# A change to a kernel

A Trainium2 kernel in Tile for eight cores. Each change is traced through the code before it is run; then its result is given, and at the end why.

## The inputs

From the reference program:

~~~python
kernel_name = 'mk_adaln_d1_jaxref_r8_ce9e51'
~~~

The reference program's inputs, by name, type and shape, before any split over the cores:

~~~text
L0_attn_x: bfloat16 [8, 512, 128]
L0_attn_W_in: bfloat16 [256, 128]
L0_attn_W_state: bfloat16 [128, 128]
L0_attn_W_dt: bfloat16 [128, 128]
L0_attn_b_dt: bfloat16 [128]
L0_attn_A_log: bfloat16 [128]
L0_attn_W_C: bfloat16 [128, 128]
L0_attn_D: bfloat16 [128]
L0_attn_W_out: bfloat16 [128, 128]
L0_ffn_Wq: bfloat16 [128, 128]
L0_ffn_bq: bfloat16 [128]
L0_ffn_Wk: bfloat16 [128, 128]
L0_ffn_bk: bfloat16 [128]
L0_ffn_Wv: bfloat16 [128, 128]
L0_ffn_bv: bfloat16 [128]
L0_ffn_Wo: bfloat16 [128, 128]
L0_ffn_bo: bfloat16 [128]
L0_ffn_Wg: bfloat16 [128, 8]
L0_ffn_bg: bfloat16 [8]
L0_ffn_W1: bfloat16 [8, 128, 512]
L0_ffn_b1: bfloat16 [8, 512]
L0_ffn_W2: bfloat16 [8, 512, 128]
L0_ffn_b2: bfloat16 [8, 128]
L0_ffn_g1: bfloat16 [128]
L0_ffn_be1: bfloat16 [128]
L0_ffn_g2: bfloat16 [128]
L0_ffn_be2: bfloat16 [128]
L0_c: bfloat16 [8, 128]
L0_wmod: bfloat16 [128, 768]
~~~

## The kernel

This version passes the check below.

~~~python
import numpy as np
import ml_dtypes
from concourse import mybir
import concourse.bass as bass
from concourse.libnrt import PhysicalAddress, logical_to_physical_core_id
from concourse.replica_groups import get_dma_mask_from_physical
BF = mybir.dt.bfloat16
F32 = mybir.dt.float32
I32 = mybir.dt.int32
AX = mybir.AxisListType
ACT = mybir.ActivationFunctionType
ALU = mybir.AluOpType
PE_, ACT_, DVE_ = mybir.EngineType.PE, mybir.EngineType.Activation, mybir.EngineType.DVE
PSUM = bass.MemoryType.PSUM
def input_shard_spec():
    all8 = ("core_a", "core_b", "hbm")
    return {"L0_attn_x": (all8, None, None), "L0_c": (all8, None)}
def _consts():
    ident = np.eye(128, dtype=np.float32)
    hm = (np.arange(128)[:, None] % 32 // 8 == np.arange(4)[None, :]).astype(np.float32)
    sw = np.eye(128, dtype=np.float32)[np.arange(128) ^ 4]
    h16 = (np.arange(128)[:, None] // 8 == np.arange(16)[None, :]).astype(np.float32)
    last = (np.arange(128) == 127).astype(np.float32)[:, None]
    c1 = np.eye(128, dtype=np.float32)
    c1[127, :] = -1.0
    c1[:, 127] = 0.0
    c = np.arange(512)
    tok = (c // 256) * 256 + 2 * (c % 128) + (c % 256) // 128
    i = np.arange(128) % 8
    inv = (1.0 / 10000.0 ** (np.arange(0, 8, 2, dtype=np.float32) / 8)).astype(np.float32)
    ang = tok[None, :].astype(np.float32) * inv[i % 4][:, None]
    cos = np.cos(ang)
    sin = np.sin(ang) * np.where(i < 4, -1.0, 1.0)[:, None]
    guard = np.concatenate([h16 @ h16.T, np.ones((128, 128)), h16], axis=1)
    return (
        guard.astype(ml_dtypes.bfloat16),
        np.concatenate([ident, hm, 1.0 - last, last, c1, sw], axis=1).astype(ml_dtypes.bfloat16),
        np.stack([cos, sin], axis=1).reshape(128, 1024).astype(ml_dtypes.bfloat16),
    )
def kernel(tc, ins, outs):
    nc = tc.nc
    out = outs[0]
    I = ins
    EPS = 1e-5
    SAFE = 75.0
    SPMAX = float(np.log(np.expm1(10.0)))
    c_guard, c_small, c_rope = _consts()
    d_guard = nc.inline_tensor(c_guard, name="cst_guard")
    d_small = nc.inline_tensor(c_small, name="cst_small")
    d_rope = nc.inline_tensor(c_rope, name="cst_rope")
    with (
        tc.sbuf_pool(name="w", bufs=1) as wp,
        tc.sbuf_pool(name="pp", bufs=14) as pp,
        tc.sbuf_pool(name="hp", bufs=3) as hp,
        tc.psum_pool(name="big", bufs=3) as big,
        tc.psum_pool(name="av", bufs=1) as avp,
        tc.psum_pool(name="ms", bufs=1) as ms,
    ):
        def W(shape, dt, name):
            return wp.tile(shape, dt, name=name)
        def chain(shape, dt, name, h):
            return (avp, ms)[h].tile(shape, dt, name=name, tag=("av", "m")[h])
        x_sb = W([128, 2, 2, 128], BF, "x_sb")
        xv = I["L0_attn_x"][0].rearrange("(h p t) d -> p h t d", h=2, p=128)
        cs = W([128, 390], BF, "cs")
        win = W([128, 2, 128], BF, "win")
        wraw = W([128, 3, 128], BF, "wraw")
        wout = W([128, 128], BF, "wout")
        wmod = W([128, 768], BF, "wmod")
        rows = [W([3, 128], BF, "rowsA"), W([4, 128], BF, "rowsB"), W([4, 128], BF, "rowsC")]
        ccol = W([128, 1], BF, "ccol")
        nc.sync.dma_start(x_sb[:, 0], xv[:, 0])
        nc.scalar.dma_start(ccol[:], I["L0_c"][:, :].rearrange("o d -> d o"))
        nc.scalar.dma_start(cs[:], d_small[:, :])
        nc.scalar.preload_act_table_set("natural_log_exp_and_others")
        nc.sync.dma_start(wmod[:], I["L0_wmod"][:, :])
        nc.sync.dma_start(wraw[:, 1], I["L0_attn_W_dt"][:, :])
        nc.sync.dma_start(win[:, 0], I["L0_attn_W_in"][0:128, :])
        nc.sync.dma_start(wraw[:, 0], I["L0_attn_W_state"][:, :])
        nc.sync.dma_start(win[:, 1], I["L0_attn_W_in"][128:256, :])
        nc.sync.dma_start(x_sb[:, 1], xv[:, 1])
        RN = [
            ["L0_attn_b_dt", "L0_attn_A_log", "L0_attn_D"],
            ["L0_ffn_bq", "L0_ffn_bk", "L0_ffn_bv", "L0_ffn_bo"],
            ["L0_ffn_g1", "L0_ffn_be1", "L0_ffn_g2", "L0_ffn_be2"],
        ]
        for k in (0, 2, 1):
            tile_, names = rows[k], RN[k]
            for r, nme in enumerate(names):
                nc.gpsimd.dma_start(tile_[r : r + 1, :], I[nme][:].unsqueeze(0))
        nc.sync.dma_start(wraw[:, 2], I["L0_attn_W_C"][:, :])
        nc.sync.dma_start(wout[:], I["L0_attn_W_out"][:, :])
        wqk = W([128, 2, 128], BF, "wqk")
        nc.sync.dma_start(wqk[:, 1], I["L0_ffn_Wk"][:, :])
        nc.sync.dma_start(wqk[:, 0], I["L0_ffn_Wq"][:, :])
        rope = W([128, 2, 512], BF, "rope")
        nc.sync.dma_start(rope[:], d_rope[:, :].rearrange("p (a b) -> p a b", a=2))
        wv = W([128, 128], BF, "wv")
        nc.sync.dma_start(wv[:], I["L0_ffn_Wv"][:, :])
        wo = W([128, 128], BF, "wo")
        nc.sync.dma_start(wo[:], I["L0_ffn_Wo"][:, :])
        wg = W([128, 8], BF, "wg")
        nc.sync.dma_start(wg[:], I["L0_ffn_Wg"][:, :])
        b2 = W([128, 128], BF, "b2")
        b1p = W([128, 8, 512], BF, "b1p")
        bgp = W([128, 8], BF, "bgp")
        nc.gpsimd.memset(b2[:], 0.0)
        nc.gpsimd.memset(bgp[:], 0.0)
        w1 = W([128, 8, 512], BF, "w1")
        w2 = W([128, 8, 4, 128], BF, "w2")
        for q in range(2):
            nc.sync.dma_start(w1[:, 4 * q : 4 * q + 4], I["L0_ffn_W1"][4 * q : 4 * q + 4].rearrange("e d f -> d e f"))
        ident = cs[:, 0:128]
        eps_t = W([128, 1], F32, "eps_t")
        nc.vector.memset(eps_t[:], EPS)
        euler = W([128, 2], F32, "euler")
        nc.gpsimd.memset(euler[:], float(np.e))
        mhalf = W([128, 2], F32, "mhalf")
        nc.vector.memset(mhalf[:], -0.5)
        nc.vector.memset(b1p[:, 0:7], 0.0)
        nc.gpsimd.memset(b1p[:, 7], 0.0)
        def ln_mv(src_aps, nm):
            n = len(src_aps)
            st = W([128, n, 6], F32, nm + "_st")
            mv = W([128, n, 2], F32, nm + "_mv")
            for t, s in enumerate(src_aps):
                nc.vector.bn_stats(st[:, t], s)
            for t in range(n):
                nc.vector.bn_aggr(mv[:, t], st[:, t])
            return mv
        def ln_rstd_act(mv, nm):
            n = mv.shape[1]
            r = W([128, n], F32, nm + "_r")
            lv = W([128, n], F32, nm + "_lv")
            nc.scalar.activation(lv[:], mv[:, :, 1], ACT.Ln, bias=eps_t[:])
            nc.scalar.activation(r[:], lv[:], ACT.Exp, scale=-0.5)
            return r
        def ln_rstd_pool(mv, nm):
            n = mv.shape[1]
            r = W([128, n], F32, nm + "_r")
            lv = W([128, n], F32, nm + "_lv")
            nc.vector.tensor_scalar(lv[:], mv[:, :, 1], EPS, None, ALU.add)
            nc.gpsimd.tensor_tensor(r[:], lv[:], mhalf[:, 0:n], ALU.pow)
            return r
        def ln_stats(src_aps, nm, pool_pow):
            mv = ln_mv(src_aps, nm)
            return mv, (ln_rstd_pool if pool_pow else ln_rstd_act)(mv, nm)
        def clampg(dst, src, n, nm):
            a = W([128, n], F32, nm + "_a")
            nc.vector.scalar_tensor_tensor(a[:], src, -1.0, src, ALU.mult, ALU.max)
            s = W([128, n], F32, nm + "_s")
            nc.vector.tensor_scalar(s[:], src, 0.0, 2.0, ALU.is_ge, ALU.mult)
            nc.vector.tensor_scalar(s[:], s[:], -1.0, None, ALU.add)
            nc.vector.scalar_tensor_tensor(dst, a[:], 0.25, s[:], ALU.max, ALU.mult)
        hT = W([128, 4, 128], BF, "hT")
        h2T = W([128, 4, 128], BF, "h2T")
        qT = W([128, 512], BF, "qT")
        kT = W([128, 512], BF, "kT")
        x2 = W([128, 4, 128], F32, "x2")
        hs = W([128, 512], BF, "hs")
        KM = [W([128, 4, 256], BF, f"KM{h}") for h in range(2)]
        vaug = W([128, 4, 16, 9], BF, "vaug")
        xn = W([128, 4, 128], BF, "xn")
        xn2 = W([128, 4, 128], BF, "xn2")
        sc = W([128, 1], BF, "sc")
        ce = W([128, 2], F32, "ce")
        mod = W([128, 6], F32, "mod")
        ca1 = W([128, 1], F32, "ca1")
        cb1 = W([128, 1], F32, "cb1")
        wT = W([128, 4, 128], BF, "wT")
        A = W([128, 2, 128], BF, "A")
        col = W([128, 11], F32, "col")
        c_bdt, c_alog, c_D, _, _, c_bv, c_bo, c_g1, c_be1, c_g2, c_be2 = [col[:, k : k + 1] for k in range(11)]
        colb = W([128, 3], BF, "colb")
        rt = W([128, 4], F32, "rt")
        nrate = W([128, 1], F32, "nrate")
        hmask = W([128, 6], F32, "hmask")
        woT = W([128, 2, 128], BF, "woT")
        ga = W([128, 1], F32, "ga")
        wos = W([128, 128], BF, "wos")
        wqr = W([128, 2, 128], BF, "wqr")
        MM = W([128, 128], BF, "MM")
        w1p = W([128, 8, 512], BF, "w1p")
        bqr = W([128, 2], F32, "bqr")
        V_ = nc.vector
        S_ = nc.scalar
        T_ = nc.tensor
        def bt(shape, dt, name):
            return big.tile(shape, dt, name=name, tag="b")
        def columns(k):
            n = (3, 4, 4)[k]
            c0 = (0, 3, 7)[k]
            colps = bt([128, n], BF, f"colps{k}")
            T_.transpose(colps[:], rows[k][:], ident[0:n, 0:n])
            V_.tensor_copy(col[:, c0 : c0 + n], colps[:])
            return colps
        def apply_ln(dst, src, mv, r, h):
            for t in range(2):
                V_.tensor_scalar(dst[:, 2 * h + t], src[t], mv[:, t, 0:1], r[:, t : t + 1], ALU.subtract, ALU.mult)
        def transpose2(src, name, h):
            tp = chain([128, 2, 128], BF, f"{name}{h}", h)
            for t in range(2):
                T_.transpose(tp[:, t], src[:, 2 * h + t], ident)
            return tp
        class Half:
            def __init__(self, h):
                self.h = h
                self.sl = slice(256 * h, 256 * h + 256)
            def w(self, nm, dt=F32):
                return W([128, 256], dt, f"{nm}{self.h}")
            def stats1(self):
                self.xs = [x_sb[:, self.h, t] for t in range(2)]
                self.mv = ln_mv(self.xs, f"ln1_{self.h}")
            def rstd1_ln(self):
                self.r = W([128, 2], F32, f"ln1_{self.h}_r")
                self.lv = W([128, 2], F32, f"ln1_{self.h}_lv")
                S_.activation(self.lv[:], self.mv[:, :, 1], ACT.Ln, bias=eps_t[:])
            def rstd1_exp(self):
                S_.activation(self.r[:], self.lv[:], ACT.Exp, scale=-0.5)
            def norm1(self):
                apply_ln(xn, self.xs, self.mv, self.r, self.h)
                self.tp = transpose2(xn, "tp", self.h)
            def modulate1(self):
                dst = hT[:, 2 * self.h : 2 * self.h + 2]
                if self.h == 0:
                    V_.tensor_scalar(dst, self.tp[:], ca1[:], mod[:, 0:1], ALU.mult, ALU.add)
                else:
                    S_.activation(dst, self.tp[:], ACT.Identity, bias=mod[:, 0:1], scale=ca1[:])
                self.pz = bt([128, 4, 256], F32, f"pz{self.h}")
            def mm(self, slot, w_):
                T_.matmul(self.pz[:, slot], lhsT=w_, rhs=hT[:, 2 * self.h : 2 * self.h + 2].rearrange("d t p -> d p t"), start=True, stop=True)
            def xd_(self):
                self.xd = self.w("xd")
                V_.tensor_scalar(self.xd[:], self.pz[:, 0], c_bdt, SPMAX, ALU.add, ALU.min)
            def gs_(self):
                self.gs = self.w("gs", BF)
                V_.tensor_scalar(self.gs[:], self.pz[:, 3], -40.0, None, ALU.max)
            def decay(self, between=None):
                xe = self.w("xe")
                S_.activation(xe[:], self.xd[:], ACT.Exp)
                S_.activation(self.xd[:], xe[:], ACT.Ln, bias=1.0)
                if between:
                    between()
                self.dc = self.w("dc")
                S_.activation(self.dc[:], self.xd[:], ACT.Exp, scale=nrate[:])
            def silu_act(self, k):
                if k == 0:
                    self.sx = [self.w("eg"), self.w("lg"), self.w("sg0", BF)]
                    S_.activation(self.sx[0][:], self.gs[:], ACT.Exp, scale=-1.0)
                elif k == 1:
                    S_.activation(self.sx[1][:], self.sx[0][:], ACT.Ln, bias=1.0)
                else:
                    S_.activation(self.sx[2][:], self.sx[1][:], ACT.Exp, scale=-1.0)
            def silu_mul(self):
                self.sg = self.w("sg", BF)
                V_.tensor_tensor(self.sg[:], self.sx[2][:], self.gs[:], ALU.mult)
            def nb_(self):
                self.nb = self.w("nb")
                V_.scalar_tensor_tensor(self.nb[:], self.dc[:], -1.0, self.pz[:, 2], ALU.add, ALU.mult)
            def scan(self):
                V_.tensor_tensor_scan(hs[:, self.sl], self.dc[:], self.nb[:], 0.0 if self.h == 0 else hs[:, 255:256], ALU.mult, ALU.subtract)
            def py_(self):
                self.py = chain([128, 256], F32, f"py{self.h}", self.h)
                T_.matmul(self.py[:], lhsT=wT[:, 3], rhs=hs[:, self.sl], start=True, stop=True)
            def out_z(self):
                self.z = self.w("z", BF)
                V_.tensor_tensor(self.z[:], self.sg[:], self.py[:], ALU.mult)
            def out_po(self):
                z = self.z
                po = chain([128, 2, 128], F32, f"po{self.h}", self.h)
                zv = z[:].rearrange("d (p t) -> d t p", t=2)
                for t in range(2):
                    T_.matmul(po[:, t], lhsT=hT[:, 2 * self.h + t], rhs=woT[:, 1], start=True, stop=False)
                    T_.matmul(po[:, t], lhsT=zv[:, t], rhs=woT[:, 0], start=False, stop=True)
                self.po = po
            def resid(self):
                h = self.h
                V_.tensor_tensor(x2[:, 2 * h : 2 * h + 2], self.po[:], x_sb[:, h], ALU.add)
                self.x2s = [x2[:, 2 * h + t] for t in range(2)]
                self.mv2 = ln_mv(self.x2s, f"ln2_{h}")
            def rstd2(self):
                self.r2 = (ln_rstd_pool if self.h else ln_rstd_act)(self.mv2, f"ln2_{self.h}")
            def norm2(self):
                h = self.h
                apply_ln(xn2, self.x2s, self.mv2, self.r2, h)
                self.tq = transpose2(xn2, "tq", h)
            def modulate2(self):
                h = self.h
                tq = self.tq
                V_.tensor_scalar(h2T[:, 2 * h : 2 * h + 2], tq[:], cb1[:], mod[:, 3:4], ALU.mult, ALU.add)
            def proj(self, j, pq):
                h2f = h2T[:, 2 * self.h : 2 * self.h + 2].rearrange("p a b -> p (a b)")
                for c, w_ in enumerate((wqk[:, j], wqr[:, j])):
                    T_.matmul(pq[c], lhsT=w_, rhs=h2f, start=True, stop=True)
                setattr(self, f"pq{j}", pq)
                setattr(self, f"e{j}", W([128, 2, 256], BF, f"e{self.h}{j}"))
                setattr(self, f"t{j}", W([128, 2, 256], BF, f"t12{self.h}{j}"))
            def pbias(self, j, c):
                return (col[:, 3 + j : 4 + j], bqr[:, j : j + 1])[c]
            def evac(self, j, c):
                S_.activation(getattr(self, f"e{j}")[:, c], getattr(self, f"pq{j}")[c], ACT.Identity, bias=self.pbias(j, c))
            def turn_sb(self, j, c0, c1):
                V_.tensor_tensor(getattr(self, f"t{j}")[:, c0:c1], getattr(self, f"e{j}")[:, c0:c1], rope[:, c0:c1, self.sl], ALU.mult)
            def turn_ps(self, j, c):
                V_.scalar_tensor_tensor(getattr(self, f"t{j}")[:, c], getattr(self, f"pq{j}")[c], self.pbias(j, c), rope[:, c, self.sl], ALU.add, ALU.mult)
            def turn_sum(self, j):
                t12 = getattr(self, f"t{j}")
                V_.tensor_tensor((qT, kT)[j][:, self.sl], t12[:, 0], t12[:, 1], ALU.add)
            def rotate(self, j):
                for c in range(2):
                    self.turn_ps(j, c)
                self.turn_sum(j)
        H0, H1 = Half(0), Half(1)
        cg = W([128, 272], BF, "cg")
        h16 = W([128, 16], F32, "h16")
        nc.gpsimd.memset(vaug[:], 1.0)
        nc.sync.dma_start(b1p[127:128], I["L0_ffn_b1"][:, :].unsqueeze(0))
        nc.sync.dma_start(b2[0:8, :], I["L0_ffn_b2"][:, :])
        nc.sync.dma_start(bgp[127:128, :], I["L0_ffn_bg"][:].unsqueeze(0))
        nc.sync.dma_start(cg[:], d_guard[:, :])
        for q in range(2):
            nc.sync.dma_start(w2[:, 4 * q : 4 * q + 4], I["L0_ffn_W2"][4 * q : 4 * q + 4].rearrange("e (c p) d -> p e c d", p=128))
        def front():
            H0.stats1()
            S_.activation(ce[:, 0:1], ccol[:], ACT.Exp, scale=-1.0)
            H0.rstd1_ln()
            H0.rstd1_exp()
            V_.tensor_scalar(ce[:, 1:2], ce[:, 0:1], 1.0, None, ALU.add)
            V_.reciprocal(ce[:, 1:2], ce[:, 1:2])
            V_.tensor_tensor(sc[:], ccol[:], ce[:, 1:2], ALU.mult)
            modps = bt([128, 6], F32, "modps")
            for j in range(6):
                T_.matmul(modps[:, j : j + 1], lhsT=wmod[:, 128 * j : 128 * j + 128], rhs=sc[:], start=True, stop=True)
            tps1 = bt([128, 128], BF, "tps1")
            T_.transpose(tps1[:], wraw[:, 1], ident)
            S_.copy(wT[:, 1], tps1[:])
            H0.norm1()
            V_.tensor_copy(mod[:], modps[:])
            V_.tensor_scalar(ca1[:], mod[:, 1:2], 1.0, None, ALU.add)
            H0.modulate1()
            gav = W([128, 2], F32, "gav")
            V_.scalar_tensor_tensor(gav[:, 0:1], mod[:, 2:3], -1.0, mod[:, 2:3], ALU.mult, ALU.max)
            V_.tensor_scalar(gav[:, 1:2], mod[:, 2:3], 0.0, 2.0, ALU.is_ge, ALU.mult)
            aps1 = bt([128, 128], F32, "aps1")
            T_.matmul(aps1[:], lhsT=win[:, 0], rhs=wT[:, 1], start=True, stop=True)
            S_.copy(A[:, 1], aps1[:])
            tps0 = bt([128, 128], BF, "tps0")
            T_.transpose(tps0[:], wraw[:, 0], ident)
            S_.copy(wT[:, 0], tps0[:])
            columns(0)
            V_.tensor_scalar(gav[:, 1:2], gav[:, 1:2], -1.0, None, ALU.add)
            V_.scalar_tensor_tensor(rt[:, 0:1], c_alog, -1.0, c_alog, ALU.mult, ALU.max)
            V_.tensor_scalar(rt[:, 2:3], c_alog, 0.0, 1e-4, ALU.max, ALU.add)
            V_.scalar_tensor_tensor(ga[:], gav[:, 0:1], 0.25, gav[:, 1:2], ALU.max, ALU.mult)
            H0.mm(0, A[:, 1])
            aps0 = bt([128, 128], F32, "aps0")
            T_.matmul(aps0[:], lhsT=win[:, 0], rhs=wT[:, 0], start=True, stop=True)
            S_.activation(rt[:, 1:2], rt[:, 0:1], ACT.Exp, scale=-1.0)
            S_.copy(A[:, 0], aps0[:])
            S_.activation(rt[:, 3:4], rt[:, 1:2], ACT.Ln, bias=1.0)
            tpg = bt([128, 128], BF, "tpg")
            T_.transpose(tpg[:], win[:, 1], ident)
            H0.xd_()
            V_.tensor_copy(wT[:, 2], tpg[:])
            V_.scalar_tensor_tensor(nrate[:], rt[:, 2:3], -1.0, rt[:, 3:4], ALU.mult, ALU.subtract)
            H0.mm(2, A[:, 0])
            H1.stats1()
            H0.decay(H1.rstd1_ln)
            H1.rstd1_exp()
            H0.mm(3, wT[:, 2])
            H0.gs_()
            V_.tensor_copy(hmask[:], cs[:, 128:134])
            tpc = bt([128, 128], BF, "tpc")
            T_.transpose(tpc[:], wraw[:, 2], ident)
            columns(2)
            V_.tensor_scalar(MM[:], cs[:, 134:262], c_g1, None, ALU.mult)
            V_.tensor_copy(wT[:, 3], tpc[:])
            V_.tensor_copy(MM[:, 127:128], c_be1)
            H0.nb_()
            V_.tensor_scalar(wos[:], wout[:], ga[:], None, ALU.mult)
            H0.scan()
            for k in range(3):
                H0.silu_act(k)
            d4 = wqr[:].rearrange("p a (h two f) -> p (a h) two f", two=2, f=4)
            s4 = wqk[:].rearrange("p a (h two f) -> p (a h) two f", two=2, f=4)
            nc.gpsimd.tensor_copy(d4[:, :, 0], s4[:, :, 1])
            nc.gpsimd.tensor_copy(d4[:, :, 1], s4[:, :, 0])
            wops = bt([128, 128], BF, "wops")
            T_.transpose(wops[:], wos[:], ident)
            S_.copy(woT[:, 0], wops[:])
            S_.activation(woT[:, 1], wops[:], ACT.Copy, scale=c_D)
            H0.py_()
            H0.silu_mul()
            H1.norm1()
            H1.modulate1()
            H0.out_z()
            colpsB = columns(1)
            V_.tensor_copy(colb[:], colpsB[:, 0:3])
            H0.out_po()
            V_.tensor_scalar(cb1[:], mod[:, 4:5], 1.0, None, ALU.add)
            H0.resid()
            H1.mm(0, A[:, 1])
            H1.mm(2, A[:, 0])
            H1.mm(3, wT[:, 2])
            bqps = chain([128, 2], F32, "bqps", 1)
            T_.matmul(bqps[:], lhsT=cs[:, 262:390], rhs=colb[:, 0:2], start=True, stop=True)
            wps = [bt([128, 512], F32, "wps"), chain([128, 512], F32, "wps", 1)]
            for e in range(2):
                T_.matmul(wps[e][:], lhsT=MM[:], rhs=w1[:, e], start=True, stop=True)
            H0.rstd2()
            V_.tensor_copy(bqr[:], bqps[:])
            H1.xd_()
            H0.norm2()
            H1.gs_()
            H1.decay()
            H0.modulate2()
            H0.proj(1, [bt([128, 256], F32, f"pk0{c}")[:] for c in range(2)])
            H0.proj(0, [chain([128, 256], F32, f"pq0{c}", c)[:] for c in range(2)])
            H1.nb_()
            V_.tensor_tensor(w1p[:, 0], wps[0][:], b1p[:, 0], ALU.add)
            S_.copy(w1p[:, 1], wps[1][:])
            nc.gpsimd.tensor_tensor(w1p[96:128, 1], w1p[96:128, 1], b1p[96:128, 1], ALU.add)
            H0.evac(1, 0)
            H0.evac(1, 1)
            H0.evac(0, 1)
            H0.turn_ps(0, 0)
            H0.turn_sb(1, 0, 2)
            H0.turn_sb(0, 1, 2)
            H0.turn_sum(1)
            H0.turn_sum(0)
            mask(0, 0)
            for k in range(3):
                H1.silu_act(k)
            H1.scan()
        def front_v(h):
            pv = chain([128, 2, 128], F32, f"pv{h}", 0)
            for t in range(2):
                nc.tensor.matmul(pv[:, t], lhsT=h2T[:, 2 * h + t], rhs=wv[:], start=True, stop=True)
            nc.vector.tensor_copy(vaug[:, 2 * h : 2 * h + 2, :, 0:8], pv[:].rearrange("p t (h d) -> p t h d", d=8))
        SCL = float(1.0 / np.sqrt(8.0))
        def mask(kh, hd):
            nc.vector.tensor_scalar(KM[kh][:, hd], kT[:, 256 * kh : 256 * kh + 256], hmask[:, hd : hd + 1], None, ALU.mult)
        def heads(i):
            return [4 * (2 * (i % 2) + a) + i // 2 for a in range(2)]
        def scores(qh, kh, j, between=None):
            S = [big.tile([128, 4, 256], F32, name="s", tag="b") for _ in range(2)]
            for k2 in range(2):
                for g in range(4):
                    r = slice(32 * g, 32 * g + 32)
                    nc.tensor.matmul(S[g // 2][:, 2 * (g % 2) + k2], lhsT=KM[kh][r, j, 128 * k2 : 128 * k2 + 128], rhs=qT[r, 256 * qh : 256 * qh + 256], start=True, stop=True)
            for b in range(2):
                P[(qh, kh, 2 * j + b)] = expo(S[b])
                if between and b == 0:
                    between()
        def expo(s):
            p = pp.tile([128, 4, 256], BF, name="p", tag="p")
            nc.scalar.activation(p[:], s[:], ACT.Exp, scale=SCL)
            return p
        P = {}
        av = [avp.tile([128, 2, 16, 9], F32, name=f"av{i}", tag="av") for i in range(2)]
        def avmm(qh, i, P):
            for a in range(2):
                for t in range(2):
                    for kt in range(4):
                        nc.tensor.matmul(
                            av[qh][:, t, heads(i)[a]],
                            lhsT=P[kt // 2][:, 2 * a + kt % 2, 128 * t : 128 * t + 128],
                            rhs=vaug[:, kt, heads(i)[a]],
                            start=(kt == 0),
                            stop=(kt == 3),
                        )
        x1T = W([128, 4, 128], BF, "x1T")
        acc = W([128, 4, 128], F32, "acc")
        comb = W([128, 4, 8], F32, "comb")
        ao = W([128, 4, 128], BF, "ao")
        aoT = W([128, 4, 128], BF, "aoT")
        x1n = W([128, 4, 128], BF, "x1n")
        bo2 = W([128, 1], F32, "bo2")
        h2b = W([128, 4, 128], BF, "h2b")
        MT = W([128, 128], BF, "MT")
        wgp = W([128, 8], BF, "wgp")
        G2 = W([128, 128], F32, "G2")
        B2 = W([128, 128], F32, "B2")
        pps = None
        def prep_post():
            nonlocal pps
            pps = chain([128, 137], F32, "pps", 0)
            nc.tensor.matmul(pps[:, 0:128], lhsT=MM[:], rhs=ident, start=True, stop=True)
            nc.tensor.matmul(pps[:, 128:136], lhsT=MM[:], rhs=wg[:], start=True, stop=True)
            nc.tensor.matmul(pps[:, 136:137], lhsT=wo[:], rhs=colb[:, 2:3], start=True, stop=True)
        def prep_post_evac():
            nc.vector.tensor_copy(MT[:], pps[:, 0:128])
            nc.vector.tensor_tensor(wgp[:], pps[:, 128:136], bgp[:], ALU.add)
            nc.vector.tensor_scalar(bo2[:], pps[:, 136:137], c_bo, None, ALU.add)
        def bias_residual(h):
            for t in (2 * h, 2 * h + 1):
                nc.gpsimd.tensor_scalar(h2b[:, t], h2T[:, t], bo2[:], None, ALU.add)
        def prep_w1(*es):
            wps = [chain([128, 512], F32, "wps", k) for k in range(len(es))]
            for w_, e in zip(wps, es):
                nc.tensor.matmul(w_[:], lhsT=MM[:], rhs=w1[:, e], start=True, stop=True)
            for w_, e in zip(wps, es):
                nc.vector.tensor_tensor(w1p[:, e], w_[:], b1p[:, e], ALU.add)
        def prep_w1_in(e, h):
            wps = chain([128, 512], F32, "wps", h)
            nc.tensor.matmul(wps[:], lhsT=MM[:], rhs=w1[:, e], start=True, stop=True)
            nc.vector.tensor_tensor(w1p[:, e], wps[:], b1p[:, e], ALU.add)
        def prep_w1_act(e):
            wps = bt([128, 512], F32, "wps")
            nc.tensor.matmul(wps[:], lhsT=MM[:], rhs=w1[:, e], start=True, stop=True)
            S_.copy(w1p[:, e], wps[:])
            nc.gpsimd.tensor_tensor(w1p[96:128, e], w1p[96:128, e], b1p[96:128, e], ALU.add)
        gbr = W([128, 3, 128], F32, "gbr")
        def tail_rows():
            scb = W([128, 128], BF, "scb")
            nc.gpsimd.tensor_copy(scb[:], sc[:].to_broadcast([128, 128]))
            g2b = W([128, 2, 128], BF, "g2b")
            nc.gpsimd.tensor_copy(g2b[:, 0], c_g2.to_broadcast([128, 128]))
            nc.gpsimd.tensor_copy(g2b[:, 1], c_be2.to_broadcast([128, 128]))
            gbp = avp.tile([128, 3, 128], F32, name="gbp", tag="av")
            nc.tensor.matmul(gbp[:, 0], lhsT=scb[:], rhs=wmod[:, 640:768], start=True, stop=True)
            nc.tensor.matmul(gbp[:, 1], lhsT=g2b[:, 0], rhs=ident, start=True, stop=True)
            nc.tensor.matmul(gbp[:, 2], lhsT=g2b[:, 1], rhs=ident, start=True, stop=True)
            return gbp
        def tail_scale():
            gbc = W([128, 128], F32, "gbc")
            clampg(gbc[:], gbr[:, 0], 128, "gb")
            nc.gpsimd.tensor_tensor(G2[:], gbc[:], gbr[:, 1], ALU.mult)
            nc.gpsimd.tensor_tensor(B2[:], gbc[:], gbr[:, 2], ALU.mult)
            for t in range(4):
                nc.gpsimd.tensor_tensor(x2[:, t], x2[:, t], B2[:], ALU.add)
        cbbs = [W([128, 2, 128], BF, f"cbb{i}") for i in range(2)]
        for c_ in cbbs:
            nc.gpsimd.memset(c_[:], 0.0)
        nsafe = W([1, 1], I32, "nsafe")
        use_tm = W([128, 256], mybir.dt.uint16, "use_tm")
        nc.gpsimd.memset(use_tm[:], 0)
        ao_tm = W([128, 4, 128], BF, "ao_tm")
        nc.gpsimd.memset(ao_tm[:], 0.0)
        sq = W([128, 2, 512], BF, "sq")
        def square(j, h):
            src = (kT, qT)[j][:, 256 * h : 256 * h + 256]
            nc.gpsimd.tensor_tensor(sq[:, j, 256 * h : 256 * h + 256], src, src, ALU.mult)
        def guard():
            nc.gpsimd.tensor_copy(h16[:], cg[:, 256:272])
            nmax = W([128, 2], F32, "nmax")
            for j in range(2):
                nps = ms.tile([128, 512], F32, name=f"nps{j}", tag="m")
                nc.tensor.matmul(nps[:], lhsT=cg[:, 0:128], rhs=sq[:, j], start=True, stop=True)
                nc.vector.reduce_max(nmax[:, j : j + 1], nps[:], axis=AX.X)
                yield
            safe = W([128, 1], F32, "safe")
            nc.vector.tensor_tensor(safe[:], nmax[:, 0:1], nmax[:, 1:2], ALU.mult)
            safeb = W([128, 1], BF, "safeb")
            nc.vector.tensor_scalar(safeb[:], safe[:], 8.0 * SAFE * SAFE, None, ALU.is_le)
            yield
            cps = ms.tile([128, 1], F32, name="cps", tag="m")
            nc.tensor.matmul(cps[:], lhsT=cg[:, 128:256], rhs=safeb[:], start=True, stop=True)
            nc.vector.tensor_copy(nsafe[:], cps[0:1, :])
            yield
            yield nc.values_load(nsafe[0:1, 0:1], min_val=0, max_val=128, skip_runtime_bounds_check_because="a count of the 128 partitions")
        def attention_true_max():
            nc.vector.memset(use_tm[:], 1)
            with tc.For_i(0, 16) as hd:
                kh = W([128, 512], BF, "kh")
                nc.vector.tensor_scalar(kh[:], kT[:], h16[:, bass.ds(hd, 1)], None, ALU.mult)
                vh = W([128, 4, 8], BF, "vh")
                nc.vector.tensor_copy(vh[:], vaug[:, :, bass.ds(hd, 1), 0:8].rearrange("p a o d -> p a (o d)"))
                for qt in range(4):
                    sps = ms.tile([128, 512], F32, name=f"sps{qt}", tag="m")
                    nc.tensor.matmul(sps[:], lhsT=qT[:, 128 * qt : 128 * qt + 128], rhs=kh[:], start=True, stop=True)
                    mx = W([128, 3], F32, f"mx{qt}")
                    nc.vector.reduce_max(mx[:, 0:1], sps[:], axis=AX.X)
                    nc.vector.tensor_scalar(mx[:, 1:2], mx[:, 0:1], -SCL, None, ALU.mult)
                    pr = W([128, 4, 128], BF, f"pr{qt}")
                    nc.scalar.activation(pr[:].rearrange("p a b -> p (a b)"), sps[:], ACT.Exp, scale=SCL, bias=mx[:, 1:2], accum_out=mx[:, 2:3])
                    ptp = ms.tile([128, 4, 128], BF, name=f"ptp{qt}", tag="m")
                    for kt in range(4):
                        nc.tensor.transpose(ptp[:, kt], pr[:, kt], ident)
                    prT = W([128, 4, 128], BF, f"prT{qt}")
                    nc.vector.tensor_copy(prT[:], ptp[:])
                    ops = ms.tile([128, 8], F32, name=f"ops{qt}", tag="m")
                    for kt in range(4):
                        nc.tensor.matmul(ops[:], lhsT=prT[:, kt], rhs=vh[:, kt], start=(kt == 0), stop=(kt == 3))
                    nc.vector.reciprocal(mx[:, 0:1], mx[:, 2:3])
                    nc.vector.tensor_scalar(ao_tm[:, qt].rearrange("p (h d) -> p h d", d=8)[:, bass.ds(hd, 1)].rearrange("p o d -> p (o d)"), ops[:], mx[:, 0:1], None, ALU.mult)
        def normalise(i, between=None):
            t0 = 2 * i
            rec = W([128, 2, 16], F32, f"rec{i}")
            nc.vector.reciprocal(rec[:], av[i][:, :, :, 8])
            if between is not None:
                between()
            nc.vector.tensor_tensor(
                ao[:, t0 : t0 + 2].rearrange("p t (h d) -> p t h d", d=8),
                av[i][:, :, :, 0:8],
                rec[:].unsqueeze(3).to_broadcast([128, 2, 16, 8]),
                ALU.mult,
            )
            nc.vector.copy_predicated(
                ao[:, t0 : t0 + 2].rearrange("p t d -> p (t d)"),
                use_tm[:],
                ao_tm[:, t0 : t0 + 2].rearrange("p t d -> p (t d)"),
            )
        def top2_weights(ls, m8):
            d = W([128, 2], F32, "top_d")
            nc.vector.tensor_tensor(d[:], m8[:, :, 1], m8[:, :, 0], ALU.subtract)
            z = W([128, 2], F32, "top_z")
            nc.gpsimd.tensor_tensor(z[:], euler[:], d[:], ALU.pow)
            first = W([128, 2, 8], F32, "top_first")
            nc.vector.tensor_tensor(first[:], ls[:], m8[:, :, 0:1].to_broadcast([128, 2, 8]), ALU.is_ge)
            mk = W([128, 2, 8], F32, "mk0")
            nc.vector.tensor_tensor(mk[:], ls[:], m8[:, :, 1:2].to_broadcast([128, 2, 8]), ALU.is_ge)
            yield
            yield
            w = W([128, 2, 3], F32, "top_w")
            nc.vector.tensor_scalar(z[:], z[:], 1.0, None, ALU.add)
            nc.vector.reciprocal(w[:, :, 0], z[:])
            nc.vector.tensor_scalar(w[:, :, 1], w[:, :, 0], -1.0, 1.0, ALU.mult, ALU.add)
            nc.vector.tensor_scalar(w[:, :, 2], w[:, :, 0], 2.0, -1.0, ALU.mult, ALU.add)
            nc.vector.tensor_tensor(first[:], first[:], w[:, :, 2:3].to_broadcast([128, 2, 8]), ALU.mult)
            nc.vector.tensor_tensor(first[:], first[:], w[:, :, 1:2].to_broadcast([128, 2, 8]), ALU.add)
            nc.vector.tensor_tensor(comb[:, 0:2], mk[:], first[:], ALU.mult)
        def top2_tanh(ls, m8):
            msum = W([128, 2], F32, "msum1")
            nc.vector.tensor_tensor(msum[:], m8[:, :, 0], m8[:, :, 1], ALU.add)
            mk = W([128, 2, 8], F32, "mk1")
            nc.vector.tensor_tensor(mk[:], ls[:], m8[:, :, 1:2].to_broadcast([128, 2, 8]), ALU.is_ge)
            zz = W([128, 2, 8], F32, "zz1")
            nc.vector.scalar_tensor_tensor(zz[:], ls[:], 2.0, msum[:].unsqueeze(2).to_broadcast([128, 2, 8]), ALU.mult, ALU.subtract)
            yield
            z2 = W([128, 2, 8], F32, "z21")
            nc.scalar.activation(z2[:], zz[:], ACT.Tanh, scale=0.5)
            yield
            nc.vector.tensor_scalar(zz[:], z2[:], 0.5, 0.5, ALU.mult, ALU.add)
            nc.vector.tensor_tensor(comb[:, 2:4], mk[:], zz[:], ALU.mult)
        def post(i):
            t0 = 2 * i
            def pt(shape, dt, name):
                return big.tile(shape, dt, name=name, tag="b") if i else ms.tile(shape, dt, name=name, tag="m")
            tpa = pt([128, 2, 128], BF, name=f"tpa{i}")
            for t in range(2):
                nc.tensor.transpose(tpa[:, t], ao[:, t0 + t], ident)
            nc.vector.tensor_copy(aoT[:, t0 : t0 + 2], tpa[:])
            yield
            ps = pt([128, 2, 128], F32, name=f"ps{i}")
            for t in range(2):
                nc.tensor.matmul(ps[:, t], lhsT=h2b[:, t0 + t], rhs=ident, start=True, stop=False)
                nc.tensor.matmul(ps[:, t], lhsT=aoT[:, t0 + t], rhs=wo[:], start=False, stop=True)
            mv, r = ln_stats([ps[:, t] for t in range(2)], f"ln3_{i}", True)
            yield
            for t in range(2):
                nc.vector.tensor_scalar(x1n[:, t0 + t], ps[:, t], mv[:, t, 0:1], r[:, t : t + 1], ALU.subtract, ALU.mult)
            yield
            tpb = pt([128, 2, 128], BF, name=f"tpb{i}")
            for t in range(2):
                nc.tensor.transpose(tpb[:, t], x1n[:, t0 + t], ident)
            nc.vector.tensor_scalar(x1T[:, t0 : t0 + 2], tpb[:], hmask[:, 4:5], hmask[:, 5:6], ALU.mult, ALU.add)
            yield
            lg = pt([128, 2, 8], F32, name=f"lg{i}")
            for t in range(2):
                nc.tensor.matmul(lg[:, t], lhsT=x1T[:, t0 + t], rhs=wgp[:], start=True, stop=True)
            ls = W([128, 2, 8], F32, f"ls{i}")
            nc.vector.tensor_copy(ls[:], lg[:])
            m8 = W([128, 2, 8], F32, f"m8{i}")
            for t in range(2):
                nc.vector.max(m8[:, t], ls[:, t])
            if i == 0:
                yield from top2_weights(ls, m8)
            else:
                yield from top2_tanh(ls, m8)
            cbb = cbbs[i]
            nc.vector.tensor_copy(cbb[:, :, 0:8], comb[:, t0 : t0 + 2])
            yield
            ctp = pt([128, 2, 128], BF, name=f"ctp{i}")
            for t in range(2):
                nc.tensor.transpose(ctp[:, t], cbb[:, t], ident)
            cT = W([128, 2, 128], BF, f"cT{i}")
            nc.vector.tensor_copy(cT[:], ctp[:])
            yield
            pa = pt([128, 2, 128], F32, name=f"pa{i}")
            for t in range(2):
                nc.tensor.matmul(pa[:, t], lhsT=x1T[:, t0 + t], rhs=MT[:], start=True, stop=False)
                nc.tensor.matmul(pa[:, t], lhsT=cT[:, t], rhs=b2[:], start=False, stop=True)
            if i == 0:
                nc.vector.tensor_copy(acc[:, t0 : t0 + 2], pa[:])
            else:
                nc.vector.tensor_tensor(acc[:, t0 : t0 + 2], acc[:, t0 : t0 + 2], pa[:], ALU.add)
        def moe_up(i, e):
            u = big.tile([128, 4, 256], F32, name="u", tag="b")
            xf = x1T[:, 2 * i : 2 * i + 2].rearrange("p a b -> p (a b)")
            for c in range(4):
                nc.tensor.matmul(u[:, c], lhsT=w1p[:, e, 128 * c : 128 * c + 128], rhs=xf, start=True, stop=True)
            if (i, e) == V[-1]:
                U_last.append(u)
                return last_expert(15)
            hh = hp.tile([128, 4, 256], BF, name="hh", tag="hh")
            nc.scalar.activation(hh[:], u[:], ACT.Gelu)
            return hh
        def down_tiles(m, home):
            i, e = V[m]
            hh = HH.pop(m)
            y = [chain([128, 128], F32, f"yt{m}", home), bt([128, 128], F32, f"yt{m}b")]
            for t in range(2):
                for c in range(4):
                    nc.tensor.matmul(y[t][:], lhsT=hh[:, c, 128 * t : 128 * t + 128], rhs=w2[:, e, c], start=(c == 0), stop=(c == 3))
            for t in range(2):
                tt = 2 * i + t
                nc.vector.scalar_tensor_tensor(acc[:, tt], y[t][:], comb[:, tt, e : e + 1], acc[:, tt], ALU.mult, ALU.add)
        def moe_down(i, e, hh):
            down_acc(i, e, down_mm(i, e, hh))
        def down_mm(i, e, hh):
            y = chain([128, 2, 128], F32, "y", e % 2)
            for t in range(2):
                for c in range(4):
                    nc.tensor.matmul(y[:, t], lhsT=hh[:, c, 128 * t : 128 * t + 128], rhs=w2[:, e, c], start=(c == 0), stop=(c == 3))
            return y
        def down_acc(i, e, y):
            for t in range(2):
                tt = 2 * i + t
                if (i, e) == (1, 0):
                    nc.vector.tensor_scalar(acc[:, tt], y[:, t], comb[:, tt, e : e + 1], None, ALU.mult)
                    continue
                nc.vector.scalar_tensor_tensor(acc[:, tt], y[:, t], comb[:, tt, e : e + 1], acc[:, tt], ALU.mult, ALU.add)
        mine = [W([128, 2, 128], BF, f"mine{i}") for i in range(2)]
        every = W([128, 8, 256], BF, "every")
        GROUPS = ((1,), (2, 3), (4, 5), (6, 7))
        group = [W([128, len(ranks), 256], BF, f"group{g}") for g, ranks in enumerate(GROUPS)]
        fin = W([128, 4, 128], F32, "fin")
        def final(i):
            t0 = 2 * i
            mv, r = ln_stats([acc[:, t0 + t] for t in range(2)], f"ln4_{i}", True)
            yield
            for t in range(2):
                nc.vector.scalar_tensor_tensor(fin[:, t0 + t], acc[:, t0 + t], mv[:, t, 0:1], G2[:], ALU.subtract, ALU.mult)
            yield
            for t in range(2):
                nc.vector.scalar_tensor_tensor(mine[i][:, t], fin[:, t0 + t], r[:, t : t + 1], x2[:, t0 + t], ALU.mult, ALU.add)
        def last_expert(m):
            i, e = V[m]
            u = U_last[0]
            hh = hp.tile([128, 4, 256], BF, name="hh", tag="hh")
            for t in range(2):
                nc.scalar.activation(hh[:, :, 128 * t : 128 * t + 128], u[:, :, 128 * t : 128 * t + 128], ACT.Gelu)
            S_.preload_act_table_set("natural_log_exp_and_others")
            return hh
        def last_down():
            down_tiles(15, 1)
            mv = ln_mv([acc[:, 2 + t] for t in range(2)], "ln4_1")
            r = W([128, 2], F32, "ln4_1_r")
            lv = W([128, 2], F32, "ln4_1_lv")
            for t in range(2):
                S_.activation(lv[:, t : t + 1], mv[:, t, 1:2], ACT.Ln, bias=eps_t[:])
            for t in range(2):
                S_.activation(r[:, t : t + 1], lv[:, t : t + 1], ACT.Exp, scale=-0.5)
            for t in range(2):
                nc.vector.scalar_tensor_tensor(fin[:, 2 + t], acc[:, 2 + t], mv[:, t, 0:1], G2[:], ALU.subtract, ALU.mult)
            for t in range(2):
                nc.vector.scalar_tensor_tensor(mine[1][:, t], fin[:, 2 + t], r[:, t : t + 1], x2[:, 2 + t], ALU.mult, ALU.add)
        U = [(0, 0, j) for j in range(4)] + [(0, 1, j) for j in range(4)] + [(1, kh, j) for j in range(4) for kh in range(2)]
        V = [(i, e) for i in range(2) for e in range(8)]
        HH = {}
        U_last = []
        g_post = [post(0), post(1)]
        g_guard = guard()
        def step(g):
            return next(g, None)
        def av_of(p, b):
            qh, kh, j = U[p]
            if kh == 1:
                i = 2 * j + b
                avmm(qh, i, (P[(qh, 0, i)], P[(qh, 1, i)]))
        def slow_path(n_safe):
            with tc.If(n_safe < 128):
                attention_true_max()
        at = {p: [] for p in range(-1, 40)}
        def k1():
            pk = chain([128, 2, 256], F32, "pk1", 1)
            H1.proj(1, [pk[:, c] for c in range(2)])
        def q1():
            pq = chain([128, 2, 256], F32, "pq1", 1)
            H1.proj(0, [pq[:, c] for c in range(2)])
        gbp = []
        at[0] += [
            lambda: mask(0, 1),
            H1.py_,
            lambda: gbp.append(tail_rows()),
            H1.silu_mul,
            H1.out_z,
            lambda: nc.vector.tensor_copy(gbr[:], gbp[0][:]),
            H1.out_po,
            lambda: square(0, 0),
            lambda: square(1, 0),
        ]
        at[1] += [H1.resid, H1.rstd2, lambda: mask(0, 2), lambda: front_v(0), lambda: mask(0, 3)]
        at[2] += [prep_post, H1.norm2, prep_post_evac, H1.modulate2]
        at[3] += [k1, lambda: H1.rotate(1), lambda: mask(1, 0), lambda: front_v(1), lambda: prep_w1_act(7), lambda: mask(1, 1), q1]
        at[4] += [
            lambda: H1.rotate(0),
            lambda: square(0, 1),
            lambda: square(1, 1),
            lambda: prep_w1(2),
            lambda: mask(1, 2),
            lambda: mask(1, 3),
        ]
        at[6] += [tail_scale, lambda: bias_residual(0), lambda: bias_residual(1)]
        for p in (5, 6, 6, 7):
            at[p].insert(0, lambda: step(g_guard))
        at[8] = [lambda: slow_path(step(g_guard)), lambda: normalise(0)] + at[8]
        def p0():
            step(g_post[0])
        at[9] += [lambda: prep_w1(3, 4)]
        at[10] += [p0]
        at[11] += [lambda: prep_w1_in(5, 1)]
        at[12] += [p0]
        at[13] += [p0]
        pre = {14: p0}
        at[14] += [p0]
        mid = {15: p0}
        at[15] += [lambda: prep_w1_in(6, 1), p0]
        def attention(lo, hi):
            for p in range(lo, hi):
                qh, kh, j = U[p]
                scores(qh, kh, j, mid.get(p))
                if p in pre:
                    pre[p]()
                if p > 0:
                    av_of(p - 1, 0)
                    av_of(p - 1, 1)
                for fn in at[p]:
                    fn()
        def up(m):
            if m < 16:
                HH[m] = moe_up(*V[m])
        def moe():
            tc.keep_in_program_order(nc.scalar.preload_act_table_set("gelu_and_others"))
            up(0)
            av_of(15, 0)
            up(1)
            av_of(15, 1)
            normalise(1, lambda: step(g_post[0]))
            up(2)
            step(g_post[0])
            for m in range(15):
                if m in (4, 8):
                    y = down_mm(*V[m], HH.pop(m))
                    step(g_post[1])
                    down_acc(*V[m], y)
                elif m >= 13:
                    down_tiles(m, m % 2)
                else:
                    moe_down(*V[m], HH.pop(m))
                if m == 6:
                    step(g_post[1])
                if m in (7, 9, 10):
                    step(g_final)
                if m == 10:
                    exchange_first()
                up(m + 3)
                if m in (0, 1, 2, 5, 10, 11):
                    step(g_post[1])
            last_down()
            store(0)
            to_root()
        g_final = final(0)
        for g in range(4):
            nc.gpsimd.memset(group[g][:], 0.0)
        with tc.collective(replica_groups=[list(range(8))], shared_outs=[every[:], *(g_[:] for g_ in group)], sems=5) as cc:
            def exchange_first():
                cc.remote_dma_broadcast_einops(every[:], mine[0][:].rearrange("p a b -> p (a b)"), remote_sem=cc.sems[0], repeat="R p f -> S p R f")
            def to_root():
                for arm in tc.SwitchCoreId([mybir.EngineType.Pool], n=128):
                    r = arm.logical % 8
                    phys = [logical_to_physical_core_id(arm.logical - r + k, arm.node_id_4) for k in range(8)]
                    masks = [get_dma_mask_from_physical(p, phys[0]) for p in phys]
                    root = PhysicalAddress.from_phys(phys[0])
                    for g, ranks in enumerate(GROUPS):
                        for t in range(2 if r in ranks else 0):
                            cc.remote_dma(
                                group[g][:, ranks.index(r), 128 * t : 128 * t + 128],
                                mine[1][:, t],
                                remote_sem=cc.sems[1 + g],
                                pid=root.pnc,
                                routing_id=root.rid,
                                dma_engine_mask=masks[r],
                            )
                        if r == 0:
                            cc.wait_inc(cc.sems[1 + g], sum(2 * masks[k].bit_count() for k in ranks), acquire=[group[g][:]])
            def store(i):
                ov = out[:, 256 * i : 256 * i + 256].rearrange("r (p t) d -> p r (t d)", t=2)
                if i == 0:
                    cc.wait_inc(cc.sems[0], 16, acquire=[every[:]])
                    for q in range(2):
                        nc.sync.dma_start(ov[:, 4 * q : 4 * q + 4], every[:, 4 * q : 4 * q + 4])
                else:
                    nc.scalar.dma_start(ov[:, 0], mine[1][:].rearrange("p a b -> p (a b)"))
                    for g, eng in ((0, nc.sync), (1, nc.scalar), (2, nc.sync), (3, nc.sync)):
                        ranks = GROUPS[g]
                        eng.dma_start(ov[:, ranks[0] : ranks[-1] + 1], group[g][:])
            with tc.manual_schedule(engines={PE_, ACT_, DVE_, mybir.EngineType.Pool}):
                front()
                attention(0, 16)
                moe()
            store(1)
~~~

## The check

Each version is built for the chip and then run in the instruction-level simulator with its race detector on. The run must end, and the outputs must be finite and agree with the reference within bounds. A version can fail by a data race, a semaphore race, a deadlock, NaN or inf, wrong values, a read of memory that it has not written, or a refusal by the build. The simulator fills memory that was never written with NaN and refuses most reads of bytes that still belong to an earlier tile. Tile gives a tile its slot at its first write; tiles of one tag take their slots in the order in which the code first writes them, while other ready work may be reordered; a deadlock over slots is found when the kernel is built.

## Change 1, to the kernel above

~~~diff
--- before.py
+++ after.py
@@ -505,11 +505,6 @@
             wps = chain([128, 512], F32, "wps", h)
             nc.tensor.matmul(wps[:], lhsT=MM[:], rhs=w1[:, e], start=True, stop=True)
             nc.vector.tensor_tensor(w1p[:, e], wps[:], b1p[:, e], ALU.add)
-        def prep_w1_act(e):
-            wps = bt([128, 512], F32, "wps")
-            nc.tensor.matmul(wps[:], lhsT=MM[:], rhs=w1[:, e], start=True, stop=True)
-            S_.copy(w1p[:, e], wps[:])
-            nc.gpsimd.tensor_tensor(w1p[96:128, e], w1p[96:128, e], b1p[96:128, e], ALU.add)
         gbr = W([128, 3, 128], F32, "gbr")
         def tail_rows():
             scb = W([128, 128], BF, "scb")
@@ -793,7 +788,7 @@
         ]
         at[1] += [H1.resid, H1.rstd2, lambda: mask(0, 2), lambda: front_v(0), lambda: mask(0, 3)]
         at[2] += [prep_post, H1.norm2, prep_post_evac, H1.modulate2]
-        at[3] += [k1, lambda: H1.rotate(1), lambda: mask(1, 0), lambda: front_v(1), lambda: prep_w1_act(7), lambda: mask(1, 1), q1]
+        at[3] += [k1, lambda: H1.rotate(1), lambda: mask(1, 0), lambda: front_v(1), lambda: mask(1, 1), q1]
         at[4] += [
             lambda: H1.rotate(0),
             lambda: square(0, 1),
@@ -809,7 +804,7 @@
         def p0():
             step(g_post[0])
         at[9] += [lambda: prep_w1(3, 4)]
-        at[10] += [p0]
+        at[10] += [p0, lambda: prep_w1_in(7, 1)]
         at[11] += [lambda: prep_w1_in(5, 1)]
         at[12] += [p0]
         at[13] += [p0]
~~~

### Trace

1. The hunks in order.
 - Hunk 1 deletes `prep_w1_act`: a `big` tile of tag "b", a PE matmul, an ACT copy into `w1p[:, e]` and a Pool add on partitions 96:128.
 - Hunk 2 drops its call with e = 7 from `at[3]`, between `front_v(1)` and `mask(1, 1)`.
 - Hunk 3 appends `prep_w1_in(7, 1)` to `at[10]` after `p0`: a `chain` tile of tag "m" in `ms` (bufs=1), a PE matmul, and a DVE add into `w1p[:, 7]`.

2. Deleted name: does another caller remain? The printed calls of `prep_w1_act` are the one in `at[3]` alone. `front()` writes out its own copy-and-add for e = 1. No name is left dangling.

3. Who writes each expert of `w1p`? `front()` writes 0 and 1, `prep_w1(2)` in `at[4]` writes 2, `prep_w1(3, 4)` in `at[9]` writes 3 and 4, the new call in `at[10]` writes 7, `at[11]` writes 5, `at[15]` writes 6. All eight are covered. The first read of expert 7 is `moe_up(0, 7)`, from `up(m + 3)` at m = 4 inside `moe()`, well after p = 10. The last is `moe_up(1, 7)`, later still.

4. Are the inputs of the new add written on all partitions? `MM` is built in `front()`. `w1` experts 4..7 arrive with the q = 1 DMA. `b1p[:, 7]` is zeroed by `nc.gpsimd.memset(b1p[:, 7], 0.0)`, and row 127 of all experts comes from `nc.sync.dma_start(b1p[127:128], ...)`. The removed Pool add read only partitions 96:128, while the new one reads 0:128; the memset has no partition slice, so partitions 0:95 hold zeros. All these writers precede the read in the code, so Tile draws the dependences.

5. Values: the old path rounded the product to bf16 and then added the bias; the new one adds in fp32 and rounds once. `MM` column 127 is `c_be1` and the bias lies on row 127, so the sum is the same quantity, as for experts 3 to 6. No value error follows.

6. Legality: `wps` is [128, 512] fp32, 2048 bytes, exactly one PSUM bank. The DVE add has one PSUM input and one SBUF input, and writes bf16 to SBUF; the Trainium skill allows VectorE one tensor input from PSUM. The matmul is 512 columns wide, within the limit. The pools still hold 3 × 2 + 1 + 1 = 8 banks.

7. Is the single "m" slot free at `at[10]`? `guard()` takes it for `nps0`, `nps1` and `cps`, and all are read in their own steps by p = 7; the true-max branch in `at[8]` ends inside its `If`. At p = 9, `prep_w1(3, 4)` takes "av" for 3 and "m" for 4, both read by DVE adds at once. At p = 10, `p0` runs `post(0)` up to its first yield: `tpa0` takes "m", two transposes fill it, and `tensor_copy(aoT...)` reads it, its last use. Then the new `wps` takes the slot, PE waiting on that copy; the DVE add is its last reader. At p = 11 expert 5's tile follows.

8. Could the new tile fall within the life of `ps0`, which stays open across a yield? `ps0` is first written by `p0` in `at[12]` and last read by the `x1n` step in `at[13]`. The new tile comes two units earlier. That interleaving does not occur.

9. Does h = 1 clash with the open `av[1]`? `av_of(9, ...)` at p = 10 starts writing `av[1]` in tag "av", which lives until `normalise(1)`. The new call selects `(avp, ms)[1]`, tag "m", a different bank. `prep_w1(3, 4)`, which needs "av", stays at p = 9, ahead of it.

10. Engine-order cycle at p = 10? PE: transposes, then expert 7's matmul, then expert 5's. DVE: `aoT` copy, add 7, add 5. Each wait points to an earlier instruction in code order, so no cycle closes.

11. Removed block: one "b" tile goes from p = 3. Its neighbours there are the two score tiles, each released by its exp, and the next pair at p = 4. With three slots, one claimant fewer cannot raise the number of live tiles. Pool loses an add and ACT a copy; the waits lost with them protected `w1p[:, 7]` alone, which now has a single writer.

12. Weighing: the riskiest new access is the "m" slot right after `tpa0`. It is closed by `nc.vector.tensor_copy(aoT[:, t0 : t0 + 2], tpa[:])` before the yield. No fault was found; the forecast is that the version passes.

Verdict before the run: it passes the check (chance of passing: 95 in 100).

### Result

The version passed the check.

## Why change 1 passed

A near version deadlocked:

~~~text
concourse.bass_interp.DeadlockException: Deadlock detected!
Tile wps_1003 (needed by I-1004, InstMatmult from kernel.py::506) is waiting for a slot of tag 'av' of pool 'av' (bufs=1); all of that tag's slots are held by av1_213.
If the tiles on a line above must be live at the same time, raise bufs= for their tag or give some of them another tag.
Core 0, ins I-1005, InstTensorTensor from kernel.py::507 deadlocked waiting for instruction I-1004, InstMatmult from kernel.py::506 to complete in instruction I-1005
Core 0, ins I-1008, InstMatmult from kernel.py::450 deadlocked waiting for instruction I-1004, InstMatmult from kernel.py::506 to start in instruction I-1008
[cut]
~~~

From that version to this one:

~~~diff
--- before.py
+++ after.py
@@ -805,5 +805,5 @@
             step(g_post[0])
         at[9] += [lambda: prep_w1(3, 4)]
-        at[10] += [p0, lambda: prep_w1_in(7, 0)]
+        at[10] += [p0, lambda: prep_w1_in(7, 1)]
         at[11] += [lambda: prep_w1_in(5, 1)]
         at[12] += [p0]
~~~

The riskiest place is the PSUM slot that the new `prep_w1_in(7, 1)` takes at p = 10. Just before `at[10]` runs, `av_of(9, ...)` has called `avmm(1, ...)`, because `U[9]` is `(1, 1, 0)`. So `av[1]` has had its first write and holds the only slot of tag "av" until its last reads in `normalise(1)`, inside `moe()`. Those reads need the `avmm` matmuls of p = 12, 14 and of `av_of(15, ...)`, which are later on TensorE.

The near version passed `h = 0`, and `chain` maps that to `(avp, ms)[0]`, tag "av". Its message names this wait: `wps_1003`, needed by the matmul I-1004, waits for tag 'av', held by `av1_213`. I-1008, a later TensorE matmul (line 450, which is in `scores` when counted from the diff's line numbers), waits for I-1004 to start. The release of `av1` lies behind I-1004, so the wait never ends. No program results, so nothing reaches a chip.

With `h = 1` the tile takes tag "m". There the last holder is `tpa0`, and its last reader, `nc.vector.tensor_copy(aoT[:, t0 : t0 + 2], tpa[:])`, is issued in the `p0` before the new call. The deciding rule, one tile per slot until its last reader, comes from the code (`bufs=1`) and the message.

The trace in hindsight. The forecast was right. Step 9 decided it: `av[1]` is open from p = 10, and the new call takes "m" instead. Recounting `U` confirms that `av_of(8, ...)` writes nothing and `av_of(9, ...)` opens `av[1]`, so `prep_w1(3, 4)` at p = 9 still finds "av" free. Step 7's account of "m" holds: the guard's tiles end by p = 7 and `tpa0` ends before the new call. Step 8 holds too, with `ps0` living from `at[12]` to `at[13]`. The bank count 3 × 2 + 1 + 1 = 8 is right. One clause of step 11 is too narrow: the waits lost with the ACT copy guarded not `w1p[:, 7]` alone but also the deleted "b" tile, which went with them, so nothing turns on it. The pass settles the doubts about the slot, the sum and the coverage of `w1p` in the simulator; no run on a chip is shown.

To carry over. When a preparation step moves to a later point of the schedule and borrows a one-slot PSUM tag, check which long-lived tile already holds that tag there and whether its last reader is issued before the borrowed tile's first write.
